# A change to a kernel

A Trainium2 kernel in raw Bass. Each change is traced through the code before it is run; then its result is given, and at the end why.

## The inputs

From the reference program:

~~~python
kernel_name = 'mk_rec_standalone_d1_rec_r8_2362e5'
_drawn_inputs = setup_inputs
def setup_inputs(seed: int=0):
    np.random.seed(seed)
    _w = jnp.asarray
    def _rec_inputs():
        import jax
        import jax.numpy as jnp
        _rk = jax.random.key(seed)
        r_x = 8.71811e-05 + 1.00005 * jax.random.normal(jax.random.fold_in(_rk, 1), (512, 39, 16), jnp.float32)
        return r_x
    r_x = _rec_inputs()
    def _L0_rec_setup():
        import jax, jax.numpy as jnp
        import numpy as np
        B, F, D = (1024, 39, 16)
        HIDDEN = [128, 128, 128]
        def _cin(x, Ws, bs):
            F0 = x.shape[1]
            h = x
            outs = []
            n = len(Ws)
            for i, (W, b) in enumerate(zip(Ws, bs)):
                L = W.shape[-1]
                Fk = h.shape[1]
                Wr = W.reshape(F0, Fk, L)
                z = jnp.einsum('bfd,bgd->bfgd', x, h)
                cur = jax.nn.relu(jnp.einsum('bfgd,fgl->bld', z, Wr) + b[None, :, None])
                if i != n - 1:
                    h = cur[:, :L // 2]
                    direct = cur[:, L // 2:]
                else:
                    direct = cur
                outs.append(direct)
            return jnp.concatenate(outs, axis=1).sum(-1)
        key = jax.random.key(seed)
        ks = jax.random.split(key, 8)
        x = jax.random.normal(ks[0], (B, F, D), dtype=jnp.float32)
        field_nums = [F]
        Ws, bs = ([], [])
        for i, L in enumerate(HIDDEN):
            fan_in = field_nums[0] * field_nums[-1]
            lim = np.sqrt(6.0 / fan_in)
            Ws.append(jax.random.uniform(ks[1 + i], (fan_in, L), jnp.float32, -lim, lim))
            bs.append(jnp.zeros((L,), jnp.float32))
            field_nums.append(L // 2)
        return {'x': x, 'W0': Ws[0], 'W1': Ws[1], 'W2': Ws[2], 'b0': bs[0], 'b1': bs[1], 'b2': bs[2]}
    _L0_rec_all = _L0_rec_setup()
    _L0_rec_in = {k: v for k, v in _L0_rec_all.items() if k in ('W0', 'W1', 'W2', 'b0', 'b1', 'b2')}
    del _L0_rec_all
    return {'r_x': r_x, 'L0_rec_W0': _L0_rec_in['W0'], 'L0_rec_W1': _L0_rec_in['W1'], 'L0_rec_W2': _L0_rec_in['W2'], 'L0_rec_b0': _L0_rec_in['b0'], 'L0_rec_b1': _L0_rec_in['b1'], 'L0_rec_b2': _L0_rec_in['b2']}
def setup_inputs(seed=0):
    import zlib
    import numpy as np
    out = dict(_drawn_inputs(seed))
    spreads = {'L0_rec_b0': (0.0, 0.1), 'L0_rec_b1': (0.0, 0.1), 'L0_rec_b2': (0.0, 0.1)}
    factors = {}
    for name, (base, spread) in spreads.items():
        noise = np.random.default_rng([zlib.crc32(name.encode()), seed]).standard_normal(out[name].shape)
        drawn = base * np.exp(spread * noise) if base else spread * noise
        out[name] = jnp.asarray(drawn.astype(out[name].dtype))
    for name, factor in factors.items():
        out[name] = (out[name] * factor).astype(out[name].dtype)
    return out
~~~

## The kernel

This version passes the check below. Lines that stand in the diff are not repeated here, as marked.

~~~python
from contextlib import ExitStack
import concourse.bass as bass
from concourse import mybir
F32 = mybir.dt.float32
F32R = mybir.dt.float32r
ALU = mybir.AluOpType
ACT = mybir.ActivationFunctionType
P = 128
B = 512
D = 16
F = 39
L = 128
H = L // 2
GROUP = 2
# ... lines 15 to 27 stand in the diff
ORDER = [*range(8), 9, 8]
STEPS = ([(1, g, 0) for g in ORDER] + [(2, g, -1) for g in ORDER[TAIL:]]
         + [(0, g, 1) for g in range(4)] + [(2, g, 0) for g in ORDER[:TAIL]])
# ... lines 31 to 45 stand in the diff
def tally(counts):
    total, at = 0, {}
    for i in range(-1, D + 1):
# ... lines 49 to 55 stand in the diff
        return (i - STEADY) * each + at[STEADY, s]
    return after
groups_over = tally(lambda v, p, n: 1)
vect_over = tally(lambda v, p, n: int(v > 0))
pool_over = tally(lambda v, p, n: int(p > 0))
rounded_over = tally(lambda v, p, n: int(v + p > 0))
# ... lines 62 to 80 stand in the diff
STAGED = WIDE * (B // L)
def stage_at(layer, t):
    if layer < 2:
        return (2 + layer) * TILES[0] + t
    return 4 * STAGED + t if t < GROUP * TAIL else 3 * STAGED + t - GROUP * TAIL
assert stage_at(1, TILES[1]) <= 3 * STAGED >= stage_at(0, 0) + STAGED
W2_ORDER = [*ORDER[TAIL:], *ORDER[:TAIL]]
def pair_rows():
    owner = [p % Q if p < 3 * Q and p % Q < SPARE else None for p in range(P)]
    rest = [f for f in range(SPARE, F) for _ in range(3)]
    rest += range(SPARE, SPARE + sum(f is None for f in owner) - len(rest))
    rest = iter(sorted(rest))
    owner = [next(rest) if f is None else f for f in owner]
    wanted = [6 * owner.count(f) + (f < SPARE) - 1 for f in range(F)]
    has = [{(f + s) % F for s in range(1, F // 2 + 1)} for f in range(F)]
    for short in range(F):
        while len(has[short]) < wanted[short]:
            came, todo = {short: None}, [short]
            for v in todo:
                for u in range(F):
                    if u not in came and v in has[u]:
                        came[u] = v
                        todo.append(u)
            u = next(u for u in todo if len(has[u]) > wanted[u])
            while came[u] is not None:
                has[u].remove(came[u])
                has[came[u]].add(u)
                u = came[u]
    partner = [{} for _ in range(P)]
    for f in range(F):
        gs = [f, *sorted(has[f])]
        for p in (p for p in range(P) if owner[p] == f):
            for t in range(6):
                partner[p][t] = gs.pop()
        if f < SPARE:
            g = gs.pop()
            for k in range(3):
                partner[f + k * Q][6] = g
        assert not gs
    return owner, partner
def cin_kernel(nc, x3_rows, xr_rows, x_rows, w0a, w0b, w1, w1n, w2, w2n, b, ident_dram, out):
    with ExitStack() as ctx:
        def sb(name, shape, dt):
            return ctx.enter_context(nc.sbuf_tensor(name, shape, dt))
        def pb(name, shape):
            return ctx.enter_context(nc.psum_tensor(name, shape, F32))
        def sem(name):
            return ctx.enter_context(nc.semaphore(name))
        xb = [sb(f"xb{k}", [P, TILES[1], B], F32) for k in range(2)]
        xr = sb("xr", [P, TILES[0], B], F32)
        x3 = sb("x3", [P, B], F32)
# ... lines 132 to 138 stand in the diff
        direct01 = sb("direct01", [P, B], F32)
        direct2 = sb("direct2", [P, B], F32)
        sum01 = sb("sum01", [P, B], F32)
        sum2 = sb("sum2", [P, B], F32)
        bias = sb("bias", [P, 3], F32)
        less = sb("less", [P, 3], F32)
        ident = sb("ident", [P, P], F32)
        acc = {n: pb(f"acc{n}", [P, B]) for n in (0, 1, 2)}
        h = {1: pb("h_in1", [P, B]), 2: pb("h_in2", [P, B]), 0: pb("x3p", [P, B])}
# ... lines 148 to 160 stand in the diff
        vect_split, pool_split = sem("vect_split"), sem("pool_split")
        group_used = sem("group_used")
        h_ready = {1: sem("h1_ready"), 2: sem("h2_ready")}
        acc_read = {n: sem(f"acc{n}_read") for n in (0, 1, 2)}
        added01, added2 = sem("added01"), sem("added2")
        blank_ready, cleared, less_ready = sem("blank_ready"), sem("cleared"), sem("less_ready")
        turned, out_done = sem("turned"), sem("out_done")
        out_ready = [sem(f"out_ready{k}") for k in range(3)]
        turned2 = [acc[2], h[2]]
        out_rows = xr[:, 0:2, :].rearrange("p a (k c) -> p (a k) c", c=2 * L)
        half_rows = B // P // 2
        block = ctx.enter_context(nc.Block())
        @block.sync
        def _(sp):
            wide = XLOAD * GROUP
# ... lines 176 to 184 stand in the diff
                first, last = (i == 0, i == D - 2) if isinstance(i, int) else (False, False)
# ... lines 186 to 200 stand in the diff
                    elif g < TAIL:
                        sp.wait_ge(z_made, groups_over(i - 1, STEP[2, g]))
# ... lines 203 to 212 stand in the diff
            def load_native(layer, w_native):
                at, n = NATIVE[layer, NATIVE_OF[layer][0]], len(NATIVE_OF[layer])
# ... lines 215 to 225 stand in the diff
                load_x(0, 0, q)
            load_weights(1, w1, *W1_HALVES[1], w1_in[1])
            load_x(0, 0, 2)
            sp.wait_ge(x3_ready, 1)
# ... lines 230 to 238 stand in the diff
                load_weights(2, w2, t0, t1, w2_in)
            load_native(1, w1n)
            load_native(2, w2n)
            sp.dma_start(ident[:], ident_dram).then_inc(ident_in, 16)
            iteration(0, 0)
            with sp.Fori(0, (D - 4) // 2) as pair:
                iteration(2 * pair + 1, 1)
                iteration(2 * pair + 2, 0)
            iteration(D - 3, 1)
            iteration(D - 2, 0)
            rows = out.rearrange("(k p) c -> p k c", p=P)
            sp.wait_ge(out_ready[0], 1)
            sp.dma_start(rows[:, :, 0:L], out_rows[:, :, 0:L]).then_inc(out_done, 16)
            for n in range(2):
                k0, k1 = half_rows * n, half_rows * (n + 1)
                sp.wait_ge(out_ready[n + 1], 1)
                sp.dma_start(rows[:, k0:k1, L:2 * L], out_rows[:, k0:k1, L:2 * L]).then_inc(out_done, 16)
            sp.wait_ge(out_done, 48)
        @block.vector
        def _(dve):
            def make(i, s, par):
                layer, g, off = STEPS[s]
# ... lines 261 to 271 stand in the diff
                    nth = (i + off) // 2 if isinstance(i, int) else (i + off - (par + off) % 2) // 2
# ... lines 273 to 299 stand in the diff
                for s in steps_of(i):
# ... lines 301 to 306 stand in the diff
            dve.memset(sum01[:], 0.0).then_inc(cleared, 1)
            dve.memset(sum2[:], 0.0).then_inc(cleared, 1)
            folded, first = stage_at(0, 0), STEP[0, 0]
            make(-1, first, 1)
            dve.wait_ge(w0_in, 32)
            for t0, t1 in ((0, GROUP), (GROUP, TILES[0])):
                dve.tensor_tensor(stage[:, folded + t0:folded + t1, :], stage[:, t0:t1, :],
                                  stage[:, TILES[0] + t0:TILES[0] + t1, :], ALU.add).then_inc(w0_folded, 1)
            for s in range(first + 1, first + 4):
                make(-1, s, 1)
            iteration(0, 0)
            with dve.Fori(0, (D - 4) // 2) as pair:
                iteration(2 * pair + 1, 1)
                iteration(2 * pair + 2, 0)
            iteration(D - 3, 1)
            iteration(D - 2, 0)
            iteration(D - 1, 1)
            iteration(D, 0)
            dve.wait_ge(group_used, groups_over(D - 1, A_LAST))
            dve.wait_ge(added01, D)
            dve.scalar_tensor_tensor(sum01[H:L, :], acc[1][H:L, :], less[H:L, 1:2], sum01[H:L, :],
                                     ALU.max, ALU.add).then_inc(added01, 1)
            dve.wait_ge(group_used, groups_over(D - 1, B_LAST))
            dve.wait_ge(added2, D - 1)
            dve.scalar_tensor_tensor(sum2[:], acc[2][:], less[:, 2:3], sum2[:], ALU.max, ALU.add).then_inc(added2, 1)
            dve.wait_ge(added2, D)
            dve.wait_ge(group_used, groups_over(D, B_LAST))
            for n in range(2):
                cols = slice(B // 2 * n, B // 2 * (n + 1))
                dve.scalar_tensor_tensor(sum2[:, cols], acc[0][:, cols], less[:, 2:3], sum2[:, cols],
                                         ALU.max, ALU.add).then_inc(added2, 1)
            dve.wait_ge(turned, 2)
            dve.tensor_copy(out_rows[:, 0:half_rows, L:2 * L],
                            turned2[0][:, 0:B // 2].rearrange("p (k c) -> p k c", c=L)).then_inc(out_ready[1], 1)
        @block.scalar
        def _(act):
            def round_weights(layer, groups):
                for g in groups:
                    v, p, _ = MIX[layer][g]
                    if v + p:
                        at = SPLIT[layer, GROUP * g]
                        s0 = stage_at(layer, GROUP * g)
                        act.activation(wh[:, at:at + v + p, :], stage[:, s0:s0 + v + p, :], ACT.Copy).then_inc(w_rounded, 1)
            def round_products(i, s):
                v, p, _ = mix(i, s)
                rw, slot, k = P, slot_of(i, s), v + p
                if k == 0:
                    return
                if not (isinstance(i, int) and groups_over(i, s) <= RING):
                    act.wait_ge(group_used, groups_over(i, s) - RING)
# ... lines 357 to 362 stand in the diff
                    act.wait_ge(added01, i + 1)
                if h_free is not None:
                    act.wait_ge(z_made, h_free)
                for half in range(2):
                    act.activation(h[layer + 1][half * H:(half + 1) * H, :], acc[layer][0:H, :], ACT.Relu,
                                   bias=bias[0:H, layer:layer + 1]).then_inc(h_ready[layer + 1], 1)
                if layer == 1 and isinstance(i, int) and i == D - 1:
                    return
                act.activation(direct, acc[layer][H:L, :], ACT.Relu,
                               bias=bias[H:L, layer:layer + 1]).then_inc(acc_read[layer], 1)
            def relu_last(i):
                act.wait_ge(group_used, groups_over(i, B_LAST))
                act.wait_ge(added2, i)
                act.activation(direct2[:], acc[2][:], ACT.Relu, bias=bias[:, 2:3]).then_inc(acc_read[2], 1)
            def copy_x3(i, g_done):
                act.wait_ge(x3_in, 16 * (i + 3))
# ... lines 379 to 385 stand in the diff
                        relu_out(1, i, None if number and i < 1 else groups_over(i, B_LAST),
                                 groups_over(i, A_LAST), direct01[H:L, :])
                    if s == B_LAST + LAG[2] and not (number and (i < 1 or i == D - 1)):
                        relu_last(i)
# ... lines 390 to 395 stand in the diff
                        act.wait_ge(w2_in, 16 * len(W2_HALVES))
                        round_weights(2, W2_ORDER)
# ... lines 398 to 407 stand in the diff
                act.activation(h[1][half * H:(half + 1) * H, :], acc[0][0:H, :], ACT.Relu,
                               bias=bias[0:H, 0:1]).then_inc(h_ready[1], 1)
            act.wait_ge(cleared, 1)
            act.activation(sum01[0:H, :], acc[0][H:L, :], ACT.Relu, bias=bias[H:L, 0:1]).then_inc(acc_read[0], 1)
            copy_x3(-1, groups_over(-1, C_LAST))
# ... lines 413 to 426 stand in the diff
            act.wait_ge(turned, 3)
            act.activation(out_rows[:, half_rows:2 * half_rows, L:2 * L],
# ... lines 429 to 443 stand in the diff
                    if r0:
                        if parts:
                            pool.wait_ge(w_split[layer], parts)
                        pool.tensor_tensor(wh[r0:r1, k, :], stage[r0:r1, s0 + t, :], wh[r0:r1, k, :].bitcast(F32),
# ... lines 448 to 458 stand in the diff
                rw, slot = P, slot_of(i, s)
                if p == 0:
                    return
                pool.wait_ge(zh_ready, rounded_over(i, s))
# ... lines 463 to 468 stand in the diff
                pool.tensor_tensor(sum2[:], sum2[:], direct2[:], ALU.add).then_inc(added2, 1)
            def add_first(i):
                pool.wait_ge(acc_read[1], i + 1)
# ... lines 472 to 488 stand in the diff
            pool.wait_ge(less_ready, 1)
# ... lines 490 to 503 stand in the diff
        def _(pe):
            def group(i, s):
                layer, g, off = STEPS[s]
                v, p, _ = mix(i, s)
                slot, n = slot_of(i, s), tiles_of(layer, g)
                number = isinstance(i, int)
                into = acc[0] if layer == 2 and number and i + off == D - 1 else acc[layer]
                first, last = g == 0, s in (A_LAST, B_LAST, C_LAST)
                if first:
                    before_it = i + 1 if layer == 0 else i
                    if into is not acc[layer]:
                        pe.wait_ge(acc_read[0], D)
                    elif not (number and before_it < 1):
                        pe.wait_ge(acc_read[layer], before_it)
                if from_stage(i, s):
                    if layer == 0:
                        pe.wait_ge(w0_folded, 1 if g == 0 else 2)
                    elif layer == 1:
# ... lines 522 to 530 stand in the diff
                        pe.wait_ge(z_made, groups_over(i, s))
                    elif k == 0 and v:
                        pe.wait_ge(vect_split, vect_over(i, s))
                    elif k == 0:
                        pe.wait_ge(pool_split, pool_over(i, s))
                    t = GROUP * g + k
                    d = P
                    if from_stage(i, s):
                        d = Q if (layer, t) == (0, 6) else H if layer and t == HALF else P
                        terms = [(stage[0:d, stage_at(layer, t), :], z[0:d, slot, k, :])]
                    elif k >= v + p:
                        terms = [(wn[0:d, NATIVE[layer, t], :], z[0:d, slot, k, :])]
                    else:
                        at = SPLIT[layer, t]
                        hi, lo = zh[0:d, zh_at(slot) + k, :], zl[0:d, slot, k, :]
                        if (layer, t) == (0, 6):
                            terms = [(wh[:, at, :], zh[:, zh_at(slot) + k, :])]
                        elif layer and t == HALF:
                            terms = [(wh[:, at, :], hi), (wh[:, at, :], lo)]
                        else:
                            terms = [(wh[0:d, at, :], hi), (wl[0:d, at, :], hi), (wh[0:d, at, :], lo)]
                    for m, (w, zz) in enumerate(terms):
# ... lines 553 to 579 stand in the diff
                mm = pe.transpose(acc[1][:, k * L:(k + 1) * L], sum01[:, k * P:(k + 1) * P], ident[:])
            mm.then_inc(turned, 1)
            for n in range(2):
                pe.wait_ge(added2, D + 1 + n)
                for k in range(half_rows):
                    at = (half_rows * n + k) * P
                    mm = pe.transpose(turned2[n][:, k * L:(k + 1) * L], sum2[:, at:at + P], ident[:])
                mm.then_inc(turned, 1)
def kernel(**inputs):
    import numpy as np
    import concourse.bacc as bacc
    from concourse.bass_utils import run_bass_kernel_spmd
    xd = np.ascontiguousarray(inputs["r_x"]).transpose(2, 1, 0)
    xr_rows = np.zeros((D, P, TILES[0], B), xd.dtype)
    x3_rows = np.zeros((D, P, B), xd.dtype)
    owner, partner = pair_rows()
    for p in range(P):
        x3_rows[:, p] = xd[:, owner[p]]
        for t, g in partner[p].items():
            xr_rows[:, p, t] = xd[:, g]
    wide = XLOAD * GROUP
    x_rows = np.stack([xd[:, 0:F:2], xd[:, [*range(1, F, 2), F - 1]]], axis=1)
    x_rows = x_rows.reshape(D, 2, TILES[1] // wide, wide, B).transpose(0, 2, 1, 3, 4)
    x_rows = np.repeat(x_rows, H, axis=2)
    w0 = np.ascontiguousarray(inputs["L0_rec_W0"])
    w0a = np.zeros((P, TILES[0], L), w0.dtype)
    w0b = np.zeros((P, TILES[0], L), w0.dtype)
    for p in range(P):
        for t, g in partner[p].items():
            w0a[p, t] = w0[owner[p] * F + g]
            if g != owner[p]:
                w0b[p, t] = w0[g * F + owner[p]]
    wt = {}
    for n in (1, 2):
        w = np.ascontiguousarray(inputs[f"L0_rec_W{n}"])
        w = np.concatenate([w, w[(F - 1) * H:]]).reshape(TILES[n], P, L).transpose(1, 0, 2)
        wt[f"w{n}"], wt[f"w{n}n"] = w, w[:, NATIVE_OF[n]]
    arrays = {"x3_rows": x3_rows, "xr_rows": xr_rows, "x_rows": x_rows, "w0a": w0a, "w0b": w0b, **wt,
# ... lines 618 to 624 stand in the diff
    cin_kernel(nc, *args)
    return run_bass_kernel_spmd(nc, [arrays], core_ids=[0]).results[0]["out"]
~~~

## The check

Each version is built for the chip and then run in the instruction-level simulator with its race detector on. The run must end, and the outputs must be finite and agree with the reference within bounds. A version can fail by a data race, a semaphore race, a deadlock, NaN or inf, wrong values, a read of memory that it has not written, or a refusal by the build. The simulator fills memory that was never written with NaN and refuses most reads of bytes that still belong to an earlier tile. The race detector takes semaphore waits and drains, with what follows from them, as order. Queue order serves between TensorE's matmuls and transposes, except in the row-tile case below; on another engine it does not order a compute instruction's write after an earlier compute instruction's read, whatever the distance. It also counts as data races, when nothing orders them, two engines on one PSUM bank and 32-partition quadrant, reads included; two matmuls from different row tiles of one tiling mode into one bank and quadrant; and two Pool instructions in which different Q7 cores both read or both write the same 16 partitions, the cores being counted from each operand's start partition. A wait on an engine's compute instruction covers its earlier compute instructions. Most reads of SBUF or PSUM bytes last written under another tensor's name are refused, padding included.

## Change 1, to the kernel above

~~~diff
--- before.py
+++ after.py
@@ -15,13 +15,13 @@
 XLOAD = 2
 SPARE = F * (F + 1) // 2 - 6 * P
 TILES = {0: 7, 1: 20, 2: 20}
-RING = 8
-LAG = {0: 5, 1: 7, 2: 7}
+RING = 7
+LAG = {0: 5, 1: 9, 2: 7}
 Q = P // 4
-VV, PP, PN, V1 = (2, 0, 0), (0, 2, 0), (0, 1, 1), (1, 0, 0)
-PS = PP
-MIX = {0: [VV, PN, PP, V1],
-       1: [VV, PN, PP, PN, VV, PN, PP, PN, PN, PS],
+VV, PP, PN, VN, V1 = (2, 0, 0), (0, 2, 0), (0, 1, 1), (1, 0, 1), (1, 0, 0)
+PS, EARLY = PP, None
+MIX = {0: [EARLY, EARLY, EARLY, V1],
+       1: [VV, PN, PP, PN, VV, PN, PP, PN, PP, PS],
        2: [PP, PN, VV, PN, PP, PN, VV, PN, PN, PS]}
 HALF = F // 2
 TAIL = 6
@@ -31,15 +31,31 @@
 STEP = {(layer, g): s for s, (layer, g, _) in enumerate(STEPS)}
 A_LAST, B_LAST, C_LAST = STEP[1, ORDER[-1]], STEP[2, ORDER[-1]], STEP[0, 3]
 STEADY = 1
-assert len(STEPS) % RING == 0
+EARLY_GROUPS = 3
+EARLY_TILES = EARLY_GROUPS * GROUP
+IN_RING = [s for s, (layer, g, _) in enumerate(STEPS) if MIX[layer][g] is not EARLY]
+assert len(IN_RING) % RING == 0
+MADE_AFTER = {19: 0, 1: 1, 10: 2}
+ADDED_AFTER = {21: 0, 2: 1, 11: 2}
+USED_AT = {4: 0, 12: 1, 17: 2}
+def early_of(i, k, made):
+    return EARLY_GROUPS * (i if made and k == 0 else i - 1) + k
+def early_buffer(par, k, made):
+    return par if (k == 1 or (made and k == 0)) else 1 - par
+def early_count(i, par, k):
+    return (early_of(i, k, False) - early_buffer(par, k, False)) // 2 + 1
+def early_due(i, k, made):
+    if not isinstance(i, int):
+        return True
+    return 0 <= i <= D - 3 if made and k == 0 else 1 <= i <= D - 2
 def steps_of(i):
     if not isinstance(i, int):
-        return list(range(len(STEPS)))
-    return [s for s, (_, _, off) in enumerate(STEPS) if 0 <= i + off < D]
+        return IN_RING
+    return [s for s, (_, _, off) in enumerate(STEPS) if 0 <= i + off < D and (i < 1 or s in IN_RING)]
 def tiles_of(layer, g):
     return min(GROUP, TILES[layer] - GROUP * g)
 def from_stage(i, s):
-    return isinstance(i, int) and (i < 0 or (i == 0 and STEPS[s][0] > 0))
+    return isinstance(i, int) and i < 1
 def mix(i, s):
     layer, g, _ = STEPS[s]
     return (0, 0, tiles_of(layer, g)) if from_stage(i, s) else MIX[layer][g]
@@ -49,7 +65,7 @@
         for s in steps_of(i):
             total += counts(*mix(i, s))
             at[i, s] = total
-    each = sum(counts(*MIX[layer][g]) for layer, g, _ in STEPS)
+    each = sum(counts(*MIX[STEPS[s][0]][STEPS[s][1]]) for s in IN_RING)
     def after(i, s):
         if isinstance(i, int):
             return at[i, s]
@@ -62,19 +78,19 @@
 def slot_of(i, s):
     return (groups_over(i if isinstance(i, int) else STEADY, s) - 1) % RING
 def zh_at(slot):
-    return slot // 2 * 3 + slot % 2 * 2
+    return GROUP * slot
 SPLIT, NATIVE = {}, {}
 for _layer in (0, 1, 2):
-    for _t in range(TILES[_layer]):
+    for _t in range(EARLY_TILES if _layer == 0 else 0, TILES[_layer]):
         _v, _p, _n = MIX[_layer][_t // GROUP]
         assert _v + _p + _n == tiles_of(_layer, _t // GROUP)
-        assert _v + _p <= 2 - STEP[_layer, _t // GROUP] % 2
         _to = SPLIT if _t % GROUP < _v + _p else NATIVE
         _to[_layer, _t] = len(_to)
 NATIVE_OF = {layer: [t for ly, t in NATIVE if ly == layer] for layer in MIX}
-SPLIT_GROUPS = {layer: sum(v + p > 0 for v, p, _ in MIX[layer]) for layer in MIX}
+SPLIT_GROUPS = {layer: sum(v + p > 0 for v, p, _ in MIX[layer]) for layer in (1, 2)}
+W0_ROUNDED = 2
 W2_TAIL_PARTS = TILES[2] // GROUP - TAIL + 1
-W_PARTS = {layer: SPLIT_GROUPS[layer] + (layer > 0) for layer in MIX}
+W_PARTS = {0: 2, 1: SPLIT_GROUPS[1] + 1, 2: SPLIT_GROUPS[2] + 1}
 WIDE = XLOAD * GROUP
 W1_HALVES = [(0, 2 * WIDE), (2 * WIDE, TILES[1])]
 W2_HALVES = [(0, GROUP * TAIL), (GROUP * TAIL, TILES[2])]
@@ -132,7 +148,11 @@
         with nc.sbuf_tensor("z", [P, RING, GROUP, B], F32) as z:
             pass
         zl = sb("zl", [P, RING, GROUP, B], F32R)
-        zh = sb("zh", [P, RING // 2 * 3, B], F32R)
+        zh = sb("zh", [P, RING * GROUP, B], F32R)
+        zh_early = sb("zh_early", [P, 2, GROUP, B], F32R)
+        zl_early = sb("zl_early", [P, 2, GROUP, B], F32R)
+        wh_early = sb("wh_early", [P, EARLY_TILES, L], F32R)
+        wl_early = sb("wl_early", [P, EARLY_TILES, L], F32R)
         wh = sb("wh", [P, len(SPLIT), L], F32R)
         wl = sb("wl", [P, len(SPLIT), L], F32R)
         wn = sb("wn", [P, len(NATIVE), L], F32)
@@ -148,13 +168,14 @@
         zv = pb("zv", [P, 2, B])
         stage = xb[1][:].rearrange("p t (a l) -> p (t a) l", l=L)
         x_in = [[sem(f"x_in{k}_{g}") for g in range(5)] for k in range(2)]
-        xr_in = [sem(f"xr_in{g}") for g in range(2)]
-        xr_first = sem("xr_first")
+        xr_in = [sem(f"xr_in{g}") for g in range(len(MIX[0]))]
         x3_in = sem("x3_in")
         x3_ready = sem("x3_ready")
         w0_in, w1_in, w2_in, wn_in = sem("w0_in"), [sem(f"w1_in{k}") for k in range(2)], sem("w2_in"), sem("wn_in")
         bias_in, ident_in = sem("bias_in"), sem("ident_in")
-        w0_folded, w0_native = sem("w0_folded"), sem("w0_native")
+        w0_folded = sem("w0_folded")
+        early_made, early_rounded, early_used = sem("early_made"), sem("early_rounded"), sem("early_used")
+        early_in = [sem(f"early_in{k}") for k in range(2)]
         w_rounded, w_split = sem("w_rounded"), {n: sem(f"w{n}_split") for n in (0, 1, 2)}
         z_made = sem("z_made")
         zh_ready = sem("zh_ready")
@@ -176,9 +197,11 @@
             x_loads = TILES[1] // wide
             def load_x(chunk, par, q):
                 sp.dma_start(xb[par][:, wide * q:wide * (q + 1), :], x_rows[chunk, q, :, :, :]).then_inc(x_in[par][q], 16)
-            def load_shifted(chunk, q):
-                t0, t1 = wide * q, min(wide * (q + 1), TILES[0])
-                sp.dma_start(xr[:, t0:t1, :], xr_rows[chunk, :, t0:t1, :]).then_inc(xr_in[q], 16)
+            def load_shifted(chunk, g):
+                t0, t1 = GROUP * g, GROUP * g + tiles_of(0, g)
+                sp.dma_start(xr[:, t0:t1, :], xr_rows[chunk, :, t0:t1, :]).then_inc(xr_in[g], 16)
+            def early_landed(i, k, par):
+                sp.wait_ge(early_in[early_buffer(par, k, False)], 16 * early_count(i, par, k))
             def load_x3(chunk):
                 sp.dma_start(x3[:], x3_rows[chunk, :, :]).then_inc(x3_in, 16)
             def iteration(i, par):
@@ -186,15 +209,19 @@
                 if not (first or last):
                     sp.wait_ge(x3_ready, i + 2)
                     load_x3(i + 2)
+                if first:
+                    for g in range(4):
+                        sp.wait_ge(z_made, groups_over(0, STEP[0, g]))
+                        load_shifted(2, g)
                 for q in range(x_loads):
+                    if q == 3 and not (first or last):
+                        early_landed(i, 0, par)
+                        load_shifted(i + 2, 0)
                     g = max(XLOAD * q, XLOAD * q + 1, key=ORDER.index)
-                    if first and q == 0:
-                        sp.wait_ge(w0_native, sum(ly == 0 for ly, _ in NATIVE))
+                    if first and q < 3:
                         sp.wait_ge(w_split[0], W_PARTS[0])
-                        sp.wait_ge(group_used, groups_over(-1, C_LAST))
-                    elif first and q < 3:
                         sp.wait_ge(w_split[1], W_PARTS[1])
-                        sp.wait_ge(group_used, groups_over(0, A_LAST))
+                        sp.wait_ge(group_used, groups_over(0, C_LAST if q < 2 else A_LAST))
                     elif first:
                         sp.wait_ge(w_split[2], W_PARTS[2] if q > 3 else W2_TAIL_PARTS)
                         sp.wait_ge(group_used, groups_over(0, STEP[2, TAIL - 1] if q > 3 else A_LAST))
@@ -203,10 +230,13 @@
                     else:
                         sp.wait_ge(z_made, groups_over(i, STEP[2, g]))
                     load_x(i + 1, 1 - par, q)
-                if not last:
-                    for q in range(2):
-                        sp.wait_ge(z_made, groups_over(i, STEP[0, XLOAD * q + 1]))
-                        load_shifted(i + 2, q)
+                if not (first or last):
+                    early_landed(i, 1, par)
+                    load_shifted(i + 2, 1)
+                    sp.wait_ge(z_made, groups_over(i, C_LAST))
+                    load_shifted(i + 2, 3)
+                    early_landed(i, 2, par)
+                    load_shifted(i + 2, 2)
             def load_weights(layer, w, t0, t1, landed):
                 at = stage_at(layer, t0)
                 sp.dma_start(stage[:, at:at + t1 - t0, :], w[:, t0:t1, :]).then_inc(landed, 16)
@@ -215,11 +245,11 @@
                 assert [NATIVE[layer, t] for t in NATIVE_OF[layer]] == list(range(at, at + n))
                 sp.dma_start(wn[:, at:at + n, :], w_native).then_inc(wn_in, 16)
             load_x3(0)
-            sp.dma_start(xr[:, 0:GROUP, :], xr_rows[0, :, 0:GROUP, :]).then_inc(xr_first, 16)
+            load_shifted(0, 0)
             sp.dma_start(stage[:, 0:TILES[0], :], w0a).then_inc(w0_in, 16)
             sp.dma_start(stage[:, TILES[0]:2 * TILES[0], :], w0b).then_inc(w0_in, 16)
-            sp.dma_start(xr[:, GROUP:wide, :], xr_rows[0, :, GROUP:wide, :]).then_inc(xr_in[0], 16)
-            load_shifted(0, 1)
+            for g in range(1, 4):
+                load_shifted(0, g)
             sp.dma_start(bias[:], b).then_inc(bias_in, 16)
             load_weights(1, w1, *W1_HALVES[0], w1_in[0])
             for q in range(2):
@@ -230,9 +260,9 @@
             load_x3(1)
             for q in range(3, x_loads):
                 load_x(0, 0, q)
-            for q in range(2):
-                sp.wait_ge(z_made, groups_over(-1, STEP[0, XLOAD * q + 1]))
-                load_shifted(1, q)
+            for g in range(4):
+                sp.wait_ge(z_made, groups_over(-1, STEP[0, g]))
+                load_shifted(1, g)
             sp.wait_ge(x3_ready, 2)
             load_x3(2)
             for t0, t1 in W2_HALVES:
@@ -261,11 +291,8 @@
                 v, _, _ = mix(i, s)
                 rw, n, slot = P, tiles_of(layer, g), slot_of(i, s)
                 over = groups_over(i, s)
-                if layer == 0 and isinstance(i, int) and i < 0 and g == 0:
-                    dve.wait_ge(xr_first, 16)
-                    dve.wait_ge(x3_ready, 1)
-                elif layer == 0:
-                    dve.wait_ge(xr_in[g // XLOAD], 16 * (i + 2))
+                if layer == 0:
+                    dve.wait_ge(xr_in[g], 16 * (i + 2))
                     if g == 0:
                         dve.wait_ge(x3_ready, i + 2)
                 else:
@@ -273,27 +300,37 @@
                     dve.wait_ge(x_in[(par + off) % 2][g // XLOAD], 16 * (nth + 1))
                     if g == 0:
                         dve.wait_ge(h_ready[layer], 2 * (i + 1))
+                t0 = GROUP * g
+                xs = xr if layer == 0 else xb[(par + off) % 2]
                 if v:
                     if not (isinstance(i, int) and vect_over(i, s) == 1):
                         dve.wait_ge(vect_split, vect_over(i, s) - 1)
-                    to = zv[0:rw, 0:n, :]
-                else:
+                    made = dve.tensor_tensor(zv[0:rw, 0:v, :], xs[0:rw, t0:t0 + v, :],
+                                             h[layer][0:rw, :].unsqueeze(1).to_broadcast([rw, v, B]), ALU.mult)
+                if v < n:
                     if not (isinstance(i, int) and over <= RING):
                         dve.wait_ge(group_used, over - RING)
-                    to = z[0:rw, slot, 0:n, :]
-                t0 = GROUP * g
-                xs = xr if layer == 0 else xb[(par + off) % 2]
-                dve.tensor_tensor(to, xs[0:rw, t0:t0 + n, :], h[layer][0:rw, :].unsqueeze(1).to_broadcast([rw, n, B]),
-                                  ALU.mult).then_inc(z_made, 1)
+                    made = dve.tensor_tensor(z[0:rw, slot, v:n, :], xs[0:rw, t0 + v:t0 + n, :],
+                                             h[layer][0:rw, :].unsqueeze(1).to_broadcast([rw, n - v, B]), ALU.mult)
+                made.then_inc(z_made, 1)
+            def make_early(i, k):
+                d = i + 2 if k == 0 else i + 1
+                pair = xr[:, GROUP * k:GROUP * (k + 1), :]
+                dve.wait_ge(xr_in[k], 16 * (d + 1))
+                if k == 0:
+                    dve.wait_ge(x3_ready, d + 1)
+                dve.tensor_tensor(pair, pair, h[0][:].unsqueeze(1).to_broadcast([P, GROUP, B]),
+                                  ALU.mult).then_inc(early_made, 1)
             def split(i, s):
                 rw, slot = P, slot_of(i, s)
+                v = mix(i, s)[0]
                 dve.wait_ge(zh_ready, rounded_over(i, s))
                 if s == C_LAST:
                     dve.tensor_tensor(zh[Q:2 * Q, zh_at(slot), :], zv[Q:2 * Q, 0, :],
                                       zh[Q:2 * Q, zh_at(slot), :].bitcast(F32), ALU.subtract).then_inc(vect_split, 1)
                     return
-                dve.tensor_tensor(zl[0:rw, slot, :, :], zv[0:rw, :, :],
-                                  zh[0:rw, zh_at(slot):zh_at(slot) + 2, :].bitcast(F32),
+                dve.tensor_tensor(zl[0:rw, slot, 0:v, :], zv[0:rw, 0:v, :],
+                                  zh[0:rw, zh_at(slot):zh_at(slot) + v, :].bitcast(F32),
                                   ALU.subtract).then_inc(vect_split, 1)
             def iteration(i, par):
                 waiting = None
@@ -301,6 +338,8 @@
                     make(i, s, par)
                     if waiting is not None:
                         split(i, waiting)
+                    if s in MADE_AFTER and early_due(i, MADE_AFTER[s], True):
+                        make_early(i, MADE_AFTER[s])
                     waiting = s if mix(i, s)[0] else None
                 if waiting is not None:
                     split(i, waiting)
@@ -357,6 +396,14 @@
                 act.wait_ge(z_made, groups_over(i, s))
                 src = zv[0:rw, 0:k, :] if v else z[0:rw, slot, 0:k, :]
                 act.activation(zh[0:rw, zh_at(slot):zh_at(slot) + k, :], src, ACT.Copy).then_inc(zh_ready, 1)
+            def round_early(i, k, par):
+                n, at = early_of(i, k, True), early_buffer(par, k, True)
+                pair = xr[:, GROUP * k:GROUP * (k + 1), :]
+                if not (isinstance(n, int) and n < 2):
+                    act.wait_ge(early_used, n - 1)
+                act.wait_ge(early_made, n + 1)
+                act.activation(zh_early[:, at, :, :], pair, ACT.Copy).then_inc(early_rounded, 1)
+                act.activation(zl_early[:, at, :, :], pair, ACT.Copy, scale=-1.0).then_inc(early_rounded, 1)
             def relu_out(layer, i, h_free, group, direct):
                 act.wait_ge(group_used, group)
                 if layer == 1:
@@ -379,7 +426,7 @@
                 if g_done is not None:
                     act.wait_ge(z_made, g_done)
                 act.activation(h[0][:], x3[:], ACT.Copy).then_inc(x3_ready, 1)
-            def iteration(i):
+            def iteration(i, par):
                 number = isinstance(i, int)
                 for s in steps_of(i):
                     if s == (STEP[2, 0] if number and i in (0, D - 1) else A_LAST + LAG[1]):
@@ -390,6 +437,8 @@
                     if s == C_LAST + LAG[0] and not (number and i > D - 2):
                         relu_out(0, i, groups_over(i, A_LAST), groups_over(i, C_LAST), direct01[0:H, :])
                     round_products(i, s)
+                    if s in MADE_AFTER and early_due(i, MADE_AFTER[s], True):
+                        round_early(i, MADE_AFTER[s], par)
                     if s == C_LAST and not (number and i >= D - 2):
                         copy_x3(i, groups_over(i, C_LAST))
                     if number and i == 0 and s == STEP[2, 0]:
@@ -398,10 +447,9 @@
             act.wait_ge(x3_in, 16)
             act.activation(h[0][:], x3[:], ACT.Copy).then_inc(x3_ready, 1)
             act.wait_ge(w0_folded, 2)
-            round_weights(0, range(4))
-            for layer, t in NATIVE:
-                if layer == 0:
-                    act.activation(wn[:, NATIVE[0, t], :], stage[:, stage_at(0, t), :], ACT.Copy).then_inc(w0_native, 1)
+            whole = stage[:, stage_at(0, 0):stage_at(0, EARLY_TILES), :]
+            act.activation(wh_early[:], whole, ACT.Copy).then_inc(w_rounded, 1)
+            round_weights(0, (3,))
             act.wait_ge(bias_in, 16)
             act.wait_ge(group_used, groups_over(-1, C_LAST))
             for half in range(2):
@@ -413,14 +461,14 @@
             for k, (t0, t1) in enumerate(W1_HALVES):
                 act.wait_ge(w1_in[k], 16)
                 round_weights(1, [g for g in ORDER if t0 <= GROUP * g < t1])
-            iteration(0)
+            iteration(0, 0)
             with act.Fori(0, (D - 4) // 2) as pair:
-                iteration(2 * pair + 1)
-                iteration(2 * pair + 2)
-            iteration(D - 3)
-            iteration(D - 2)
-            iteration(D - 1)
-            iteration(D)
+                iteration(2 * pair + 1, 1)
+                iteration(2 * pair + 2, 0)
+            iteration(D - 3, 1)
+            iteration(D - 2, 0)
+            iteration(D - 1, 1)
+            iteration(D, 0)
             act.wait_ge(turned, 1)
             act.activation(out_rows[:, :, 0:L], acc[1][:].rearrange("p (k c) -> p k c", c=L),
                            ACT.Copy).then_inc(out_ready[0], 1)
@@ -429,15 +477,22 @@
                            turned2[1][:, 0:B // 2].rearrange("p (k c) -> p k c", c=L), ACT.Copy).then_inc(out_ready[2], 1)
         @block.gpsimd
         def _(pool):
+            def split_early_weights():
+                pool.wait_ge(w_rounded, W0_ROUNDED)
+                at, t = SPLIT[0, EARLY_TILES], stage_at(0, EARLY_TILES)
+                pool.tensor_tensor(wl_early[:], stage[:, stage_at(0, 0):t, :], wh_early[:].bitcast(F32),
+                                   ALU.subtract).then_inc(w_split[0], 1)
+                pool.wait_ge(w_split[0], 1)
+                pool.tensor_tensor(wh[2 * Q:3 * Q, at, :], stage[2 * Q:3 * Q, t, :], wh[2 * Q:3 * Q, at, :].bitcast(F32),
+                                   ALU.subtract).then_inc(w_split[0], 1)
+                pool.wait_ge(w_split[0], 2)
             def split_weights(layer, groups, rounded):
                 parts = 0
                 for n, g in enumerate(groups):
                     pool.wait_ge(w_rounded, rounded + n + 1)
                     s0, at = stage_at(layer, GROUP * g), SPLIT[layer, GROUP * g]
                     v, p, _ = MIX[layer][g]
-                    if (layer, g) == (0, 3):
-                        r0, r1, t, k = 2 * Q, 3 * Q, 0, at
-                    elif layer and g == HALF // GROUP:
+                    if g == HALF // GROUP:
                         r0, r1, t, k = H, P, 1, SPLIT[layer, HALF]
                     else:
                         r0, r1, t, k = 0, 0, 0, 0
@@ -448,11 +503,10 @@
                                            ALU.subtract).then_inc(w_split[layer], 1)
                         parts += 1
                         pool.wait_ge(w_split[layer], parts)
-                    many = {(0, 3): 0, (1, HALF // GROUP): 1, (2, HALF // GROUP): 1}.get((layer, g), v + p)
-                    if many:
-                        pool.tensor_tensor(wl[:, at:at + many, :], stage[:, s0:s0 + many, :],
-                                           wh[:, at:at + many, :].bitcast(F32), ALU.subtract).then_inc(w_split[layer], 1)
-                        parts += 1
+                    many = 1 if g == HALF // GROUP else v + p
+                    pool.tensor_tensor(wl[:, at:at + many, :], stage[:, s0:s0 + many, :],
+                                       wh[:, at:at + many, :].bitcast(F32), ALU.subtract).then_inc(w_split[layer], 1)
+                    parts += 1
                 assert parts == W_PARTS[layer]
             def split_products(i, s):
                 _, p, _ = mix(i, s)
@@ -463,6 +517,10 @@
                 hi = zh[0:rw, zh_at(slot):zh_at(slot) + p, :]
                 pool.tensor_tensor(zl[0:rw, slot, 0:p, :], z[0:rw, slot, 0:p, :], hi.bitcast(F32),
                                    ALU.subtract).then_inc(pool_split, 1)
+            def add_early(i, k, par):
+                at = early_buffer(par, k, True)
+                pool.dma_start(zl_early[:, at, :, :].bitcast(F32), xr[:, GROUP * k:GROUP * (k + 1), :],
+                               accum_op=ALU.add).then_inc(early_in[at], 16)
             def add_last(i):
                 pool.wait_ge(acc_read[2], i)
                 pool.wait_ge(added2, i)
@@ -472,17 +530,22 @@
                 pool.wait_ge(acc_read[0], i + 2)
                 pool.wait_ge(added01, i + 1)
                 pool.tensor_tensor(sum01[:], sum01[:], direct01[:], ALU.add).then_inc(added01, 1)
-            def iteration(i):
+            def iteration(i, par):
                 number = isinstance(i, int)
                 for s in steps_of(i):
+                    due = s in ADDED_AFTER and early_due(i, ADDED_AFTER[s], True)
+                    if due:
+                        pool.wait_ge(early_rounded, 2 * early_of(i, ADDED_AFTER[s], True) + 2)
                     split_products(i, s)
+                    if due:
+                        add_early(i, ADDED_AFTER[s], par)
                     if s == 1 and not (number and i < 1):
                         add_first(i - 1)
                     if s == B_LAST + LAG[2] + 1 and not (number and (i < 1 or i == D - 1)):
                         add_last(i)
             pool.memset(direct2[:], 0.0).then_inc(blank_ready, 1)
-            split_weights(0, range(4), 0)
-            split_weights(1, [g for t0, t1 in W1_HALVES for g in ORDER if t0 <= GROUP * g < t1], SPLIT_GROUPS[0])
+            split_early_weights()
+            split_weights(1, [g for t0, t1 in W1_HALVES for g in ORDER if t0 <= GROUP * g < t1], W0_ROUNDED)
             pool.wait_ge(bias_in, 16)
             pool.wait_ge(cleared, 2)
             pool.tensor_scalar(less[:], bias[:], -1.0, None, ALU.mult).then_inc(less_ready, 1)
@@ -490,14 +553,14 @@
             pool.tensor_scalar(sum01[H:L, :], sum01[H:L, :], bias[H:L, 1:2], None, ALU.add).then_inc(added01, 1)
             pool.wait_ge(added01, 1)
             pool.tensor_scalar(sum2[:], sum2[:], bias[:, 2:3], bias[:, 2:3], ALU.add, ALU.add).then_inc(added2, 1)
-            iteration(0)
-            split_weights(2, W2_ORDER, SPLIT_GROUPS[0] + SPLIT_GROUPS[1])
+            iteration(0, 0)
+            split_weights(2, W2_ORDER, W0_ROUNDED + SPLIT_GROUPS[1])
             with pool.Fori(0, (D - 4) // 2) as pair:
-                iteration(2 * pair + 1)
-                iteration(2 * pair + 2)
-            iteration(D - 3)
-            iteration(D - 2)
-            iteration(D - 1)
+                iteration(2 * pair + 1, 1)
+                iteration(2 * pair + 2, 0)
+            iteration(D - 3, 1)
+            iteration(D - 2, 0)
+            iteration(D - 1, 1)
             for s in steps_of(D):
                 split_products(D, s)
         @block.tensor
@@ -522,9 +585,6 @@
                         pe.wait_ge(w1_in[GROUP * g >= W1_HALVES[1][0]], 16)
                     else:
                         pe.wait_ge(w2_in, 16 * len(W2_HALVES))
-                elif number and i == 0 and layer == 0:
-                    pe.wait_ge(w_split[0], W_PARTS[0])
-                    pe.wait_ge(w0_native, sum(ly == 0 for ly, _ in NATIVE))
                 order = [*range(v + p, n), *range(v + p)]
                 for k in order:
                     if k == v + p:
@@ -553,27 +613,43 @@
                         mm = pe.matmul(into[:], w, zz, start=first and k == order[0] and m == 0,
                                        stop=last and k == order[-1] and m == len(terms) - 1)
                 mm.then_inc(group_used, 1)
-            def iteration(i):
+            def early_group(i, k, par):
+                at = early_buffer(par, k, False)
+                if k == 0:
+                    pe.wait_ge(acc_read[0], i + 1)
+                pe.wait_ge(early_rounded, 2 * early_of(i, k, False) + 2)
+                pe.wait_ge(early_in[at], 16 * early_count(i, par, k))
+                for m in range(GROUP):
+                    t, hi = GROUP * k + m, zh_early[:, at, m, :]
+                    pe.matmul(acc[0][:], wh_early[:, t, :], hi, start=t == 0, stop=False)
+                    pe.matmul(acc[0][:], wl_early[:, t, :], hi, start=False, stop=False)
+                    mm = pe.matmul(acc[0][:], wh_early[:, t, :], zl_early[:, at, m, :], start=False, stop=False)
+                mm.then_inc(early_used, 1)
+            def iteration(i, par):
                 for s in steps_of(i):
+                    if s == C_LAST and early_due(i, USED_AT[s], False):
+                        early_group(i, USED_AT[s], par)
                     group(i, s)
+                    if s in USED_AT and s != C_LAST and early_due(i, USED_AT[s], False):
+                        early_group(i, USED_AT[s], par)
             def stay_busy(count):
                 for _ in range(count):
                     pe.matmul(acc[2][:], direct2[:, 0:L], direct2[:], start=True, stop=True)
             pe.wait_ge(blank_ready, 1)
             stay_busy(5)
-            iteration(-1)
+            iteration(-1, 1)
             stay_busy(3)
-            iteration(0)
-            pe.wait_ge(w_split[1], W_PARTS[1])
-            pe.wait_ge(w_split[2], W_PARTS[2])
+            iteration(0, 0)
+            for layer in W_PARTS:
+                pe.wait_ge(w_split[layer], W_PARTS[layer])
             pe.wait_ge(wn_in, 16 * 2)
             with pe.Fori(0, (D - 4) // 2) as pair:
-                iteration(2 * pair + 1)
-                iteration(2 * pair + 2)
-            iteration(D - 3)
-            iteration(D - 2)
-            iteration(D - 1)
-            iteration(D)
+                iteration(2 * pair + 1, 1)
+                iteration(2 * pair + 2, 0)
+            iteration(D - 3, 1)
+            iteration(D - 2, 0)
+            iteration(D - 1, 1)
+            iteration(D, 0)
             pe.wait_ge(ident_in, 16)
             pe.wait_ge(added01, D + 1)
             for k in range(B // P):
@@ -618,7 +694,7 @@
               "b": np.stack([inputs[f"L0_rec_b{n}"] for n in range(3)], axis=1),
               "ident": np.eye(P, dtype=np.float32)}
     arrays = {f"in_{k}": np.ascontiguousarray(v) for k, v in arrays.items()}
-    nc = bacc.Bacc("TRN2", target_bir_lowering=False, num_devices=1)
+    nc = bacc.Bacc("TRN2", target_bir_lowering=False, num_devices=1, dynamic_dma_scratch_size=1024)
     args = [nc.dram_tensor(k, v.shape, mybir.dt.from_np(v.dtype), kind="ExternalInput").ap()
             for k, v in arrays.items()]
     args.append(nc.dram_tensor("out", (B, 2 * L), F32, kind="ExternalOutput").ap())
~~~

### Trace

1. The diff in order.
 - Constants: `RING` 8→7, `LAG[1]` 7→9, layer 0 groups 0-2 `EARLY`, layer 1 g8 PN→PP.
 - Tables: `IN_RING`, `MADE_AFTER`, `ADDED_AFTER`, `USED_AT`, `early_*` helpers. `from_stage` covers i=0 whole, and `zh_at` is `GROUP * slot`.
 - Weights: `SPLIT`, `W_PARTS`, `W0_ROUNDED`.
 - SBUF: z/zl ring, larger zh, four `_early` tensors, DMA scratch 1024.
 - Semaphores: `xr_in` ×4, `early_made`, `early_rounded`, `early_used`, `early_in` ×2. `xr_first` and `w0_native` go.
 - sync: new xr reload order and first-trip stage waits.
 - vector: `make` split by v, `make_early` in place in xr.
 - scalar: `round_early`, `wh_early`.
 - gpsimd: `split_early_weights`, accumulating DMA.
 - tensor: `early_group` into acc[0].

2. Step table. s0-9 are layer 1, s10-13 layer 2 g6,7,9,8, s14-17 layer 0, s18-23 layer 2 g0-5. `IN_RING` drops 14,15,16: 21 = 3·7, so the assert holds. Totals: i=-1 gives 4, i=0 gives 24, and (1,s0) is 25, slot 3. (2,s0) is 46, slot 45%7=3, so loop slots repeat. For symbolic i=1, `groups_over(i-1,s18)` = 40-21 = 19, and the true (0,s18) is 4+10+4+1 = 19. C_LAST gives 39-21 = 18, also true.

3. Could `EARLY` = None be unpacked? `tally` calls `mix`, which returns `tiles_of` for i<1, and i≥1 lists only `IN_RING`. The `SPLIT` loop starts at tile 6 for layer 0, and `round_weights(0, (3,))` touches V1 only. No unpacking of None is reached.

4. Space per partition.
 - xb 81920, xr 14336, x3 2048: 98304.
 - zl 28672, zh 28672: 155648.
 - zh_early and zl_early 16384: 172032. wh_early and wl_early 6144: 178176.
 - `SPLIT` has 1+16+15 = 32 entries, so wh and wl take 32768: 210944. `NATIVE` 9 → 4608: 215552.
 - direct/sum tensors 8192: 223744. bias and less 24 (64 if padded), ident 512: 224320 at most.
 The trn2 active size is 229376, less 1024 scratch = 228352, leaving 4032. The Trainium skill's SBUF page puts usable space near 208 KiB only because 16 KiB is taken for descriptors, and this change shrinks that. The sum fits.

5. Is 1024 of scratch enough for the Pool DMA? Each partition moves one contiguous 4096-byte run: on the write side 8 data descriptors per engine plus one completion descriptor. At 16 bytes each that is 144 bytes per engine on that side, which is small. The exact ring check is unseen.

6. Early numbering. Chunk d, group k is n = 3(d-2)+k. Made k=0 at i gives 3i, parity i → `par`. k=1 gives 3(i-1)+1, parity i → `par`. k=2 → `1 - par`. Used k=0 → `1 - par`. Counts are n=0→1, n=1→1, n=2→2 on buffer 0. Producer and consumer name the same buffer.

7. First trip. At i=0, s19, `make_early(0,0)` waits xr_in[0]≥48 and x3_ready≥3. Loads of chunks 0, 1, 2 give 48, the third after `z_made` of (0,s14). `copy_x3(0)` at s17 gives x3_ready 3, and load_x3(2) was already issued. ACT after s19 waits early_made≥1. Pool at s21 waits early_rounded≥2, then adds. PE at (1,s4) waits acc_read[0]≥2 (from -1 and 0), early_rounded≥2 and early_in[0]≥16. All are reached.

8. Middle trip, i=5. k=1 is n=13: ACT waits early_used≥12, meaning n=11, used at (4,s17). k=2, n=14, waits for 13 (n=12, used at s4). k=0, n=15, waits for 14 (n=13, used at s12). Each use precedes the new write in step order. sync at q==3 waits for n=12's add, issued at (4,s21), then loads chunk 7 group 0, which DVE needs at (5,s19). Groups 1, 3 and 2 follow their own add or `z_made`. No cycle appears.

9. Last trips. `make_early` k=0 runs to i=13 (chunk 15), k=1,2 to i=14, and uses run to i=14. sync's last xr load is chunk 15 at i=13. acc_read[0] ends at 16, matching `pe.wait_ge(acc_read[0], D)` before layer 2 borrows acc[0].

10. Do two V groups meet in DVE, where `make` would wait on a split not yet issued? V steps are 0, 4, 10, 17, 20. None are adjacent, nor are 23→0. A V group now skips the `group_used` wait on DVE, yet `split` writes zl. ACT's `group_used, groups_over(i, s) - RING` precedes `zh_ready`, which `split` waits on, so the old slot is free.

11. Does x3p survive? `make_early` k=1,2 read h[0] in the next iteration, while `copy_x3(i, ...)` overwrites it after `z_made` of s17. That instruction follows s10's early product on DVE, and a wait on it covers the earlier ones. PSUM access stays ordered.

12. xr is multiplied in place, then read by ACT twice and by the DMA. `pool.wait_ge(early_rounded, ... + 2)` puts both ACT instructions before the DMA. The DMA page warns that an accumulate reads its destination and writes it later. ACT's write is complete before issue, and PE and the sync reload wait for full multiples of 16. n+2 on the same semaphore is issued only after PE used n, so increments cannot mix.

13. Does the arithmetic hold? ACT writes -round(z), and the DMA adds z, leaving z - zh. This is the former lo part, left as unrounded float32 bytes under an F32R tensor. The residual is short, so precision is kept. Source and destination are both F32, so no cast joins the accumulate. Whether the builder objects to an F32 writer of an F32R matmul operand is not printed.

14. Stage lifetime. Layer 0 weights sit at 14-20 and layer 1 at 21-40. q=0,1 (tiles 0-31) wait `C_LAST` of i=0 and q=2 waits A_LAST, with w_split[0] and [1] complete. ACT's reads come before the splits. w_split[0] reaches 2 and w_rounded 2, then 12, as `split_weights` expects. Layer 2 tail parts are 1+1+2+1 = 5, as the constant says.

15. Accumulation. `start=t == 0` only on the first early matmul, then tile 6 at s17 with start False, since g=3. In i=0 the staged groups start at g=0. Tile 6 uses wh rows 64-95 rewritten by Pool after `w_split[0]`≥1, all operands starting at partition 64.

16. Moved relu. 9+9 = 18 equals `STEP[2, 0]`, an `IN_RING` step. It precedes `round_products(s18)`, and DVE at s18 waits h_ready[2], which ACT gives needing only group_used A_LAST and z_made B_LAST. 20, 21 and 22 are in the ring too. The removed PE wait for `W_PARTS[0]` reappears before the loop, and i=0 reads stage.

17. Weighing. No certain fault was found. The riskiest access is the accumulating DMA into `zl_early`, closed by `pool.wait_ge(early_rounded, ...)` before it and `pe.wait_ge(early_in[at], ...)` after it. What remains is builder acceptance of the small scratch and of the F32 view. The forecast is a pass.

Verdict before the run: it passes the check (chance of passing: 80 in 100).

### Result

The version passed the check.

## Why change 1 passed

A near version failed with a data race:

~~~text
RaceCondition: Single-core race (core 0)
WRITE(xr) without proper synchronization with prior op READ(xr) which is Activation instruction #33, but this WRITE is only synchronized with Activation instructions through #32. The current op is SDMA packets on HWDGE queue of SP (qSPDynamicHW) engines 0,1,2,3,4,5,6,7,8,9,10,11,12,13,14,15 (#36 on engine 0).
Prior Instruction I-1032 : ACT Activation out=[dt.float32r@zh_early_set:[[2048, 128], [1, 1024]]] in=[dt.float32@xr_set:[[3584, 128], [1, 1024]], 0, 1, 0] func=ActivationFunctionType.Copy  update:S[early_rounded]++1
[cut]
~~~

From that version to this one (the hunks that bear on the fault; 7 others are left out):

~~~diff
--- before.py
+++ after.py
@@ -402,6 +403,6 @@
                     act.wait_ge(early_used, n - 1)
                 act.wait_ge(early_made, n + 1)
+                act.activation(zh_early[:, at, :, :], pair, ACT.Copy).then_inc(early_rounded, 1)
                 act.activation(zl_early[:, at, :, :], pair, ACT.Copy, scale=-1.0).then_inc(early_rounded, 1)
-                act.activation(zh_early[:, at, :, :], pair, ACT.Copy).then_inc(early_rounded, 1)
             def relu_out(layer, i, h_free, group, direct):
                 act.wait_ge(group_used, group)
@@ -535,5 +536,5 @@
                     due = s in ADDED_AFTER and early_due(i, ADDED_AFTER[s], True)
                     if due:
-                        pool.wait_ge(early_rounded, 2 * early_of(i, ADDED_AFTER[s], True) + 1)
+                        pool.wait_ge(early_rounded, 2 * early_of(i, ADDED_AFTER[s], True) + 2)
                     split_products(i, s)
                     if due:
~~~

The place where this could most easily break is the xr pair. `make_early` multiplies it in place, ACT reads it twice, the Pool DMA reads it, and SP reloads it. SP's guard written for these reads is `early_landed`, which waits for the accumulating DMA. That DMA must therefore be issued only after both ACT reads. The line that ensures this is `pool.wait_ge(early_rounded, 2 * early_of(i, ADDED_AFTER[s], True) + 2)`.

The near version wrote `zl_early` first, `zh_early` second, and Pool waited for `+ 1`. The DMA needed only the `zl_early` result, so its data were right, but its completion proved only the first ACT read done. The message matches: SP's HWDGE write of xr is synchronized through Activation #32, while the prior read, #33, is the copy into `zh_early`.

Here zh comes first and zl last, and `+ 2` covers both. Swapping the order alone under `+ 1` would leave the zl read and write uncovered (not run).

The deciding rule is that a DMA's completion semaphore carries order from earlier compute instructions only as far as its issuer's waits and drains cover them. It follows from the code and the message, with the check's rule that a wait on an engine's compute instruction covers its earlier compute instructions.

The trace in hindsight. The forecast was right. Step 12 decided it: `+ 2` puts both ACT instructions before the DMA, and the SP reload waits for that DMA.

Step 16 is false in "needing only group_used A_LAST and z_made B_LAST": for layer 1 `relu_out` also has `act.wait_ge(added01, i + 1)`. Pool meets it with `add_first(i - 1)` at s1, and for i = 0 with the bias addition before `iteration(0, 0)`, so nothing hangs.

Step 10 is also wrong in "now skips": the removed lines show that a group with `v` waited only on `vect_split` before the change too. Its conclusion about the old slot stands.

The recounts agree: slots 3 and 3, 32 `SPLIT` entries, 224320 bytes against 228352, and `acc_read[0]` ending at 16. Step 5 left the ring check unseen, and step 13 left the F32 view open. The pass settles that the build and simulator accept both, not how a chip behaves.

To carry over. When a buffer's reload is guarded only by the completion of one reader's DMA, check that the DMA's issuer waited for every other reader of that buffer, not just for the one that produced the DMA's operand.
